# A change to a kernel

A Trainium2 kernel in Tile. Each change is traced through the code before it is run; then its result is given, and at the end why.

## The inputs

The reference program's inputs, by name, type and shape:

~~~text
x: float32 [1, 2048, 256]
ctx_1024: float32 [1, 1601, 256]
mask_BxSxS2_ik0: int32 [1, 2048, 1601]
g_xattn: float32 [2]
g_ffn: float32 [2]
L0_xattn_wq: float32 [256, 256]
L0_xattn_bq: float32 [256]
L0_xattn_wk: float32 [256, 256]
L0_xattn_bk: float32 [256]
L0_xattn_wv: float32 [256, 256]
L0_xattn_bv: float32 [256]
L0_xattn_wo: float32 [256, 256]
L0_xattn_bo: float32 [256]
L0_ffn_w1s: float32 [256, 1024]
L0_ffn_w2s: float32 [256, 1024]
L0_ffn_w3s: float32 [1024, 256]
L0_ffn_W1: float32 [8, 256, 1024]
L0_ffn_W2: float32 [8, 256, 1024]
L0_ffn_W3: float32 [8, 1024, 256]
L0_ffn_Wg: float32 [256, 8]
L1_xattn_wq: float32 [256, 256]
L1_xattn_bq: float32 [256]
L1_xattn_wk: float32 [256, 256]
L1_xattn_bk: float32 [256]
L1_xattn_wv: float32 [256, 256]
L1_xattn_bv: float32 [256]
L1_xattn_wo: float32 [256, 256]
L1_xattn_bo: float32 [256]
L1_ffn_W_gate_router: float32 [256, 8]
L1_ffn_expert_bias: float32 [8]
L1_ffn_Wg: float32 [8, 256, 192]
L1_ffn_Wu: float32 [8, 256, 192]
L1_ffn_Wd: float32 [8, 192, 256]
L1_ffn_Wg_s: float32 [256, 192]
L1_ffn_Wu_s: float32 [256, 192]
L1_ffn_Wd_s: float32 [192, 256]
~~~

## The kernel

This version passes the check below. Parts that the changes do not touch are left out, as marked.

~~~python
from collections import deque
from contextlib import ExitStack
import concourse.bass as bass
import concourse.tile as tile
from concourse import mybir
F32 = mybir.dt.float32
F32R = mybir.dt.float32r
BF16 = mybir.dt.bfloat16
F16 = mybir.dt.float16
I32 = mybir.dt.int32
U32 = mybir.dt.uint32
U8 = mybir.dt.uint8
AF = mybir.ActivationFunctionType
ALU = mybir.AluOpType
AX = mybir.AxisListType
S = 2048
D = 256
H = 16
DK = 16
SK = 1601
NT = S // 128
NQ = S // 512
E = 8
WIN = 512
KR = 49
# ... lines 26 to 29 left out
class Net:
    def __init__(self, ctx, tc, aps, out):
        self.ctx, self.tc, self.nc = ctx, tc, tc.nc
        self.a = aps
        self.out = out
        en = ctx.enter_context
        self.cp = en(tc.tile_pool(name="const", bufs=1))
        self.sp = en(tc.tile_pool(name="sb", bufs=1))
        self.dp = en(tc.tile_pool(name="dr", bufs=1, space=bass.MemoryType.DRAM))
        self.n = 0
        self.phase = en(ExitStack())
        self.lines = {"a": deque(), "p": deque(), "k": deque()}
    def begin(self, na, nb):
        self.phase.close()
        self.pp = self.phase.enter_context(
            self.tc.tile_pool(name=self.nm("ps"), bufs=1, space=bass.MemoryType.PSUM))
        self.wp = self.phase.enter_context(self.tc.tile_pool(name=self.nm("wp"), bufs=1))
        self.na, self.nb = na, nb
    def wb(self, tag, shape, dt=F32, bufs=1):
        return self.wp.tile(shape, dt, tag=tag, name=self.nm(tag), bufs=bufs)
    def nm(self, s):
        self.n += 1
        return f"{s}_{self.n}"
    def sb(self, tag, shape, dt=F32, bufs=1):
        return self.sp.tile(shape, dt, tag=tag, name=self.nm(tag), bufs=bufs)
    def psA(self):
        return self.pp.tile([128, 2, 512], F32, tag="A", name=self.nm("A"), bufs=self.na)
    def psB(self):
        return self.pp.tile([128, 512], F32, tag="B", name=self.nm("B"), bufs=self.nb)
    def dram(self, tag, shape, dt=F32):
        return self.dp.tile(shape, dt, tag=self.nm(tag), name=self.nm(tag))
    def const(self, tag, shape, dt=F32):
        return self.cp.tile(shape, dt, tag=tag, name=tag)
    def slot(self, n=1):
        for name in "apk":
            if n and self.lines[name]:
                self.advance(name)
                n -= 1
    def advance(self, name):
        line = self.lines[name]
        if next(line[0], "end") == "end":
            line.popleft()
    def finish(self, name, gen=None):
        line = self.lines[name]
        while line if gen is None else gen in line:
            self.advance(name)
    def put(self, name, gen):
        self.lines[name].append(gen)
        return gen
    def setup(self):
        nc, a = self.nc, self.a
        self.begin(2, 4)
        self.ident = self.const("ident", [128, 128])
        self.ones = self.const("ones", [128, 128])
        nc.vector.memset(self.ones, 1.0)
        self.xc = self.const("xc", [128, NT, D])
        self.ctxT = self.sb("S", [128, 2, SK])
        cv = a["ctxT"].rearrange("(k p) n -> p k n", p=128)
        xr = self.xin = a["x"].rearrange("b (t p) d -> p (b t) d", p=128)
        blk8f = self.const("blk8f", [128, 8])
        nc.sync.dma_start(self.xc[:, 0:4, :], xr[:, 0:4, :])
        nc.sync.dma_start(self.ident, a["c_ident"])
        nc.sync.dma_start(blk8f, a["c_blk8"])
# ... lines 93 to 110 left out
        nc.sync.dma_start(self.ctt, a["c_ctt"])
        self.iot16 = self.const("iot16", [128, 128], F16)
        nc.vector.tensor_copy(self.iot16, self.iot)
        self.blk8 = self.const("blk8", [128, 8], BF16)
# ... lines 115 to 132 left out
        nc.vector.tensor_scalar(t.bitcast(I32), ve.bitcast(I32), 1, None, ALU.logical_shift_right)
        nc.vector.tensor_scalar(y.bitcast(I32), t.bitcast(I32), -1, 0x5F3759DF, ALU.mult, ALU.add)
        for _ in range(3):
            nc.vector.tensor_tensor(t, y, y, ALU.mult)
            nc.vector.scalar_tensor_tensor(t, t, -0.5, ve, ALU.mult, ALU.mult)
            nc.vector.scalar_tensor_tensor(y, t, 1.5, y, ALU.add, ALU.mult)
        return mv, y
    def ln(self, qc, put, xn_dram=None):
        nc = self.nc
        mv, y = self.ln_stats([self.xc[:, 4 * qc + i, :] for i in range(4)])
        xn = [None] * 4
        def normal(i):
            xn[i] = self.sb("xn", [128, D], bufs=3)
            nc.vector.tensor_scalar(xn[i], self.xc[:, 4 * qc + i, :], mv[:, i, 0:1], y[:, i:i + 1],
                                    ALU.subtract, ALU.mult)
            if xn_dram is not None:
                nc.sync.dma_start(xn_dram[(4 * qc + i) * 128:(4 * qc + i + 1) * 128, :], xn[i])
        for h in range(2):
            for i in (2 * h, 2 * h + 1):
                normal(i)
            yield
            pb = self.psB().rearrange("p (k n) -> p k n", k=2)
            for i in range(2):
                for k in range(2):
                    nc.tensor.transpose(pb[:, k, 128 * i:128 * i + 128],
                                        xn[2 * h + i][:, 128 * k:128 * k + 128], self.ident)
            put(pb, 256 * h)
    def put_plain(self, xnT):
        def put(pb, c0):
            self.nc.vector.tensor_copy(xnT[:, :, c0:c0 + 256], pb)
        return put
    def put_split(self, xh, xl):
        def put(pb, c0):
            self.nc.scalar.copy(xh[:, :, c0:c0 + 256], pb)
            self.nc.vector.tensor_tensor(xl[:, :, c0:c0 + 256], pb,
                                         xh[:, :, c0:c0 + 256].bitcast(F32), ALU.subtract)
        return put
    def attn_weights(self, L, which="qkvo"):
        nc, a = self.nc, self.a
        w = {}
        for nme in which:
            w[nme] = self.sb(f"w{nme}", [128, 2, D], bufs=2 if nme in "kv" else 1)
            nc.sync.dma_start(w[nme], a[f"L{L}_w{nme}T"].rearrange("(k p) e -> p k e", p=128))
            b = "b" + nme
            if nme in "qk":
                w[b] = self.sb(b, [128, 2], bufs=2)
                nc.sync.dma_start(w[b], a[f"L{L}_{b}"])
            else:
                w[b] = self.sb(b, [128, D], bufs=2)
                nc.sync.dma_start(w[b], a[f"L{L}_{b}"].partition_broadcast(128))
# ... lines 183 to 197 left out
    def keys(self, L, w, k0, n):
# ... lines 199 to 205 left out
        def piece(hf, c):
# ... lines 207 to 209 left out
            for k in range(2):
                nc.tensor.matmul(ps[:, :m], w["k"][:, k, 128 * hf:128 * hf + 128],
                                 self.ctxT[:, k, k0 + c0:k0 + c0 + m], start=k == 0, stop=k == 1)
            hi, lo, pn = yield from self.split_rows(ps, m, w["bk"][:, hf:hf + 1])
            nc.vector.tensor_reduce(kmx[:, hf, c:c + 1], pn[0:8, :m], AX.X, ALU.max)
            hs = slice(8 * hf, 8 * hf + 8)
# ... lines 216 to 220 left out
        return kd, kmax, [piece(hf, c) for hf in range(2) for c in range(nck)]
    def query_half(self, L, w, qc, hf, xnT, kmax):
        nc = self.nc
        ps = self.psB()
        for k in range(2):
            nc.tensor.matmul(ps, w["q"][:, k, 128 * hf:128 * hf + 128], xnT[:, k, :],
                             start=k == 0, stop=k == 1)
        hi, lo, pn = yield from self.split_rows(ps, 512, w["bq"][:, hf:hf + 1])
        sh = self.sb("shf", [8, 512], F32R)
        nc.vector.tensor_scalar(sh, pn[0:8, :], kmax[:, hf:hf + 1], -0.505, ALU.add, ALU.mult)
# ... lines 231 to 235 left out
    def query_load(self, n):
        qv = self.qd[n // 2].rearrange("(pr j) r n -> j r pr n", j=2)
        p = 2 * (n % 2)
        for j in range(2):
            self.nc.sync.dma_start(self.q2[n % 3][KR * j:KR * j + KR, j].bitcast(F32),
                                   qv[j, :, p:p + 2])
    def query_tiles(self):
        self.q2 = []
        self.qd = {}
        for i in range(3):
            t = self.sb("q2", [128, 2, 2, 512], F32R, bufs=3)
            self.nc.gpsimd.memset(t.bitcast(F32), 0.0)
            self.q2.append(t)
    def values(self, w, va, c, k0, m, u=None):
# ... lines 250 to 255 left out
        nc.vector.tensor_tensor(va[:m, c, :, 0:DK], v3,
                                w["bv"][:m].rearrange("p (h d) -> p h d", d=DK), ALU.add)
        if u is not None:
            nc.vector.tensor_scalar(va[:m, c, :, 0:DK], va[:m, c, :, 0:DK], u, None, ALU.mult)
            nc.vector.tensor_copy(va[:m, c, :, DK], u.to_broadcast([m, H]))
        return
        yield
    def attention(self, L, w, kmax, keys_of, values_of, chunks, g, per_slot, work):
        nc = self.nc
        sums = self.sb("sums", [128, NT, H], bufs=2)
        ans, waiting = {}, {}
        def ahead(qc):
            xnT = self.sb("xnT", [128, 2, 512], bufs=2)
            yield from self.ln(qc, self.put_plain(xnT))
            yield
            for hf in range(2):
                yield from self.query_half(L, w, qc, hf, xnT, kmax)
                yield
        def load(n):
            while n // 2 not in self.qd:
                self.slot(3)
            self.query_load(n)
        def heads(qc, hg, avs):
            yield
            tp = self.psB()
            for i in range(4):
                nc.tensor.transpose(tp[:, 128 * i:128 * i + 128], avs[:, 128 * i:128 * i + 128],
                                    self.ident)
            t4 = tp.rearrange("p (t h e) -> p t h e", t=4, h=4)
            sm = sums[:, 4 * qc:4 * qc + 4, 4 * hg:4 * hg + 4]
            nc.vector.tensor_scalar(sm, t4[:, :, :, DK], 1e-30, None, ALU.max)
            rc = self.sb("rc", [128, 4, 4], bufs=2)
            nc.vector.reciprocal(rc, sm)
            nc.vector.tensor_tensor(
                ans[qc][:, :, 64 * hg:64 * hg + 64].rearrange("p t (h d) -> p t h d", d=DK),
                t4[:, :, :, 0:DK], rc.unsqueeze(3).to_broadcast([128, 4, 4, DK]), ALU.mult)
        def out(qc):
            an = ans.pop(qc)
            aT = self.sb("xnT", [128, 2, 512], bufs=2)
            for k in range(2):
                yield
                tp = self.psB()
                for i in range(4):
                    nc.tensor.transpose(tp[:, 128 * i:128 * i + 128],
                                        an[:, i, 128 * k:128 * k + 128], self.ident)
                nc.vector.tensor_copy(aT[:, k, :], tp)
            for i in range(4):
                yield
                po = self.psB()
                for k in range(2):
                    nc.tensor.matmul(po[:, :D], aT[:, k, 128 * i:128 * i + 128], w["o"][:, k, :],
                                     start=k == 0, stop=k == 1)
                bo = self.sb("yb", [128, D], bufs=2)
                nc.vector.tensor_tensor(bo, po[:, :D], w["bo"], ALU.add)
                self.add_to(4 * qc + i, bo, g)
        def first():
            self.put("a", ahead(0))
            for n in range(3):
                load(n)
        def rest():
            va = values_of()
            pend = None
            av = None
            def pv():
                nonlocal av
                n, c, m, pts = pend
                if c == 0:
                    av = self.psB()
                for i in range(4):
                    nc.tensor.matmul(av[32 * i:32 * i + 32, :], va[:m, c, 4 * (n % 4) + i, :],
                                     pts[i // 2][:m, i % 2, :], start=c == 0,
                                     stop=c == len(chunks) - 1, skip_group_check=True)
                if c == len(chunks) - 1:
                    if n - 2 in waiting:
                        self.finish("p", waiting.pop(n - 2))
                    avs = self.sb("avs", [128, 512], bufs=2)
                    nc.vector.tensor_copy(avs, av)
                    if n % 4 == 0:
                        ans[n // 4] = self.sb("an", [128, 4, D], bufs=2)
                    waiting[n] = self.put("p", heads(n // 4, n % 4, avs))
                    if n % 4 == 3:
                        self.last_out = self.put("p", out(n // 4))
            for n in range(4 * NQ):
                kt = keys_of(n)
                if n % 4 == 0 and n // 4 + 1 < NQ:
                    self.put("a", ahead(n // 4 + 1))
                work(n)
                for ci, (k0, m) in enumerate(chunks):
                    pts = []
                    for pr in range(2):
                        ps = self.psA()
                        for j in range(2):
                            nc.tensor.matmul(ps[:m, j, :], kt[:2 * KR, pr, k0:k0 + m],
                                             self.q2[n % 3][:2 * KR, j, pr, :],
                                             start=True, stop=True)
                        pt = self.sb("P", [128, 2, 512], bufs=4)
                        nc.scalar.activation(pt[:m], ps[:m], AF.Exp, scale=0.25)
                        pts.append(pt)
                    if pend is not None:
                        pv()
                    pend = (n, ci, m, pts)
                    self.slot(per_slot)
                if n + 3 < 4 * NQ:
                    load(n + 3)
            pv()
            self.put("p", self.sums_bad(sums, L))
        return first, rest
    def sums_bad(self, sums, L):
        nc = self.nc
        s2 = sums.rearrange("p a b -> p (a b)")
        ok = self.sb("xg", [128, NT * H], bufs=2)
        ok2 = self.sb("xg", [128, NT * H], bufs=2)
        nc.vector.tensor_scalar(ok, s2, 1e-25, None, ALU.is_ge)
        nc.vector.tensor_scalar(ok2, s2, 1e25, None, ALU.is_le)
        nc.vector.tensor_tensor(ok, ok, ok2, ALU.mult)
        nc.vector.tensor_reduce(self.flags[:, L:L + 1], ok, AX.X, ALU.min)
        yield
    def attn0(self):
        nc, a = self.nc, self.a
        k0 = SK - WIN
        CH = [(128 * i, 128) for i in range(4)]
        w = self.w0
        kd, kmax, pieces = self.keys(0, w, k0, WIN)
        self.lines["a"].extend(pieces)
        self.query_tiles()
        va = self.wb("W3", [128, 4, H, 32], bufs=2)
        nc.gpsimd.memset(va, 0.0)
        k64 = self.wb("W12", [128, 8, WIN], F32R, bufs=2)
        for c in range(4):
            self.put("k", self.values(w, va, c, k0 + 128 * c, 128, self.u[:, c:c + 1]))
        self.lines["k"].extend(self.kv1())
        def work(n):
            if n % 2:
                self.mask_rows(n // 2)
            if n == 13:
                self.finish("k")
                self.lines["k"].extend(self.ffn0_setup())
                self.put("p", self.ffn0_norm(0))
            if n == 15:
                self.finish("k")
                self.ffn0_weights()
        while self.lines["a"]:
            self.slot(2)
        kv = kd.rearrange("(pr j) r n -> j r pr n", j=2)
# ... lines 400 to 421 left out
    def mask_rows(self, i):
        nc = self.nc
        mi = self.wb("W12", [128, 2, SK], I32, bufs=2)
        nc.gpsimd.dma_start(mi, self.a["mask"][0, 256 * i:256 * i + 256, :].rearrange(
            "(t p) n -> p t n", p=128))
        for t in range(2):
            df = self.sb("shf", [128, SK], U8)
            nc.vector.scalar_tensor_tensor(df, mi[:, t, :], 0, self.mrow, ALU.not_equal,
                                           ALU.not_equal,
                                           accum_out=self.mbad[:, 2 * i + t:2 * i + t + 1])
    def ranks(self, z, wins):
        nc = self.nc
        sh = [128, z.shape[1], E, E]
        za, zb = z.unsqueeze(3).to_broadcast(sh), z.unsqueeze(2).to_broadcast(sh)
        gt = self.sb("sq", sh, BF16, bufs=2)
        ge = self.sb("sq", sh, BF16, bufs=2)
        u = self.ctt[:, 136 + E * (E + 1):].rearrange("p (a b) -> p a b", b=E)
        nc.vector.tensor_tensor(gt, za, zb, ALU.is_gt)
        nc.vector.tensor_tensor(ge, za, zb, ALU.is_ge)
        nc.vector.tensor_tensor(ge, ge, u.unsqueeze(1).to_broadcast(sh), ALU.mult)
        nc.vector.tensor_tensor(gt, gt, ge, ALU.max)
        nc.vector.tensor_reduce(wins, gt, AX.X, ALU.add)
    def chosen(self, wins, n):
        oh = self.sb("rto", [128, NT, E], bufs=3)
        self.nc.vector.tensor_scalar(oh, wins, float(n), None, ALU.is_equal)
        return oh
    def plan(self, ohs, nb):
        nc = self.nc
        if len(ohs) == 2:
            oa = self.sb("rto", [128, NT, E], bufs=3)
            nc.vector.tensor_tensor(oa, ohs[0], ohs[1], ALU.add)
        else:
            oa = ohs[0]
        yield
        pc = self.psB()
        o2 = oa.rearrange("p t e -> p (t e)")
        nc.tensor.matmul(pc[:, 256:257], o2, self.ones[:, 0:1], start=True, stop=True)
        cb = self.sb("rtc", [128, 128])
        nc.vector.tensor_copy(cb, pc[:, 256:257].to_broadcast([128, 128]))
        nc.tensor.matmul(pc[:, 0:128], self.tri, o2, start=True, stop=False)
        nc.tensor.matmul(pc[:, 0:128], cb, self.ctt[:, 0:128], start=False, stop=True)
        nc.tensor.matmul(pc[:, 128:136], cb, self.ctt[:, 128:136], start=True, stop=True)
        ni = self.sb("rti", [128, E], I32)
        nc.vector.tensor_scalar(ni, pc[:, 128:136], 127.0, None, ALU.add)
        nc.vector.tensor_scalar(ni, ni, 7, None, ALU.logical_shift_right)
        bm = self.sb("rtq", [128, E + 1, E], bufs=2)
        nc.vector.tensor_tensor(bm, self.ctt[:, 136:136 + E * (E + 1)].rearrange("p (a b) -> p a b", b=E),
                                ni.unsqueeze(1).to_broadcast([128, E + 1, E]), ALU.mult)
        be = self.sb("rte", [128, E + 1])
        nc.vector.tensor_reduce(be, bm, AX.X, ALU.add)
        g = self.sb("rtg", [128, NT, E])
        nc.vector.scalar_tensor_tensor(g, be[:, 0:E].unsqueeze(1).to_broadcast([128, NT, E]), 128.0,
                                       pc[:, 0:128].rearrange("p (t e) -> p t e", e=E),
                                       ALU.mult, ALU.add)
        tk = self.psB()[:, :nb]
        places = []
        for c, oh in enumerate(ohs):
            gm = self.sb("rtq", [128, NT, E], bufs=2)
            pf = self.sb("rtm", [128, NT], bufs=2)
            nc.vector.tensor_tensor(gm, g, oh, ALU.mult)
            nc.vector.tensor_reduce(pf, gm, AX.X, ALU.add)
            bi = self.sb("rpb", [128, NT], I32, bufs=2)
            nc.vector.tensor_scalar(bi, pf, -1.0, None, ALU.add)
            nc.vector.tensor_scalar(bi, bi, 7, None, ALU.logical_shift_right)
            bf = self.sb("rpf", [128, NT], bufs=2)
            nc.vector.tensor_copy(bf, bi)
            rf = self.sb("rpr", [128, NT], bufs=2)
            nc.vector.scalar_tensor_tensor(rf, bf, -128.0, pf, ALU.mult, ALU.add)
            nc.vector.tensor_scalar(rf, rf, -1.0, None, ALU.add)
            places.append((bf, rf))
        yield
        rows = []
        for c, (bf, rf) in enumerate(places):
            o1 = self.sb("an", [128, NT, 128], F16, bufs=2)
            o3 = self.sb("hl", [128, NT, nb], F16, bufs=2)
            o2 = self.sb("avs", [128, NT, nb], F16, bufs=2)
            sh = [128, NT, nb]
            nc.vector.tensor_tensor(o2, self.iot16[:, 0:nb].unsqueeze(1).to_broadcast(sh),
                                    bf.unsqueeze(2).to_broadcast(sh), ALU.is_equal)
            nc.vector.tensor_tensor(o3, o2, self.ctok.unsqueeze(2).to_broadcast(sh), ALU.mult)
            for h in range(2):
                ts = slice(8 * h, 8 * h + 8)
                nc.vector.tensor_tensor(o1[:, ts], self.iot16.unsqueeze(1).to_broadcast([128, 8, 128]),
                                        rf[:, ts].unsqueeze(2).to_broadcast([128, 8, 128]),
                                        ALU.is_equal)
                for t in range(8 * h, 8 * h + 8):
                    nc.tensor.matmul(tk, o1[:, t], o3[:, t], start=c == 0 and t == 0,
                                     stop=c == len(ohs) - 1 and t == NT - 1)
            rows.append((o1, o2))
            yield
        tok = self.sb("rtok", [128, NB1], I32)[:, :nb]
        nc.vector.tensor_scalar(tok, tk, -1.0, 0.0, ALU.add, ALU.max)
        tf = self.sb("rtt", [128, NB1])[:, :nb]
        nc.vector.tensor_scalar(tf, tk, 0.0, 2.0 * S, ALU.is_equal, ALU.mult)
        dst = self.sb("rtd", [128, NB1], I32)[:, :nb]
        nc.vector.scalar_tensor_tensor(dst, tk, -1.0, tf, ALU.add, ALU.add)
        eb = self.sb("shf", [1, nb, E])
        nc.vector.tensor_tensor(eb, self.iot[0:1, 0:nb].unsqueeze(2).to_broadcast([1, nb, E]),
                                be[0:1, 1:E + 1].unsqueeze(1).to_broadcast([1, nb, E]), ALU.is_ge)
        ef = self.sb("rtf", [1, nb])
        nc.vector.tensor_reduce(ef, eb, AX.X, ALU.add)
        ei = self.sb("rtei", [1, NB1], I32)
        nc.vector.tensor_scalar(ei[:, :nb], ef, 7.0, None, ALU.min)
        self.planned = ei, tok, dst, rows
    def zero_rows(self, t):
        z = self.sb("xn", [128, D], bufs=3)
        self.nc.gpsimd.memset(z, 0.0)
        self.nc.sync.dma_start(t.rearrange("(t p) d -> p t d", p=128),
                               z.unsqueeze(1).to_broadcast([128, NT, D]))
        return t
    def gather(self, xg, xnd, tok, b):
        self.nc.gpsimd.indirect_dma_start(
            out=xg, out_offset=None, in_=xnd,
            in_offset=bass.IndirectOffsetOnAxis(ap=tok[:, b:b + 1].bitcast(U32), axis=0))
    def scatter(self, ys, y, dst, b, op=ALU.bypass):
        self.nc.gpsimd.indirect_dma_start(
            out=ys, out_offset=bass.IndirectOffsetOnAxis(ap=dst[:, b:b + 1].bitcast(U32), axis=0),
            in_=y, in_offset=None, compute_op=op, bounds_check=S - 1, oob_is_err=False)
    def block_input(self, xg):
        nc = self.nc
        tp = self.psB()
        for k in range(2):
            nc.tensor.transpose(tp[:, 128 * k:128 * k + 128], xg[:, 128 * k:128 * k + 128],
                                self.ident)
        xT = self.sb("xgT", [128, 2, 128], bufs=2)
        nc.vector.tensor_copy(xT.rearrange("p k n -> p (k n)"), tp[:, 0:256])
        return xT
    def add_to(self, t, r, g):
        xt = self.xc[:, t, :]
        self.nc.vector.scalar_tensor_tensor(xt, r, g, xt, ALU.mult, ALU.add)
    def logits(self, qc, parts, lg):
        nc = self.nc
        pl = self.psB()
        n = 2 * len(parts)
        for i in range(4):
            for m in range(n):
                x, w = parts[m // 2]
                nc.tensor.matmul(pl[:, E * i:E * i + E], x[:, m % 2, 128 * i:128 * i + 128],
                                 w[:, m % 2, :], start=m == 0, stop=m == n - 1)
        nc.vector.tensor_copy(lg[:, 4 * qc:4 * qc + 4, :].rearrange("p t e -> p (t e)"),
                              pl[:, 0:4 * E])
    def ffn0_setup(self):
# ... lines 564 to 571 left out
        nc.vector.tensor_tensor(f["rl"], wr, f["rh"].bitcast(F32), ALU.subtract)
        f["xnd"] = self.dram("xn0", [S, D])
        f["lg"] = self.sb("lg", [128, NT, E])
        f["wins"] = self.sb("rwin", [128, NT, E])
        f["ys"] = self.zero_rows(self.dram("ys0", [S, D]))
        f["x"] = {}
        def low(i):
            raw = f["raw"] = self.wb("W3", [128, 2048], bufs=2)
            nc.sync.dma_start(raw, a["L0_s"][:, 2048 * i:2048 * i + 2048])
            yield
            for c in range(0, 2048, 512):
                h = self.sb("wk", [128, 512], F32R, bufs=2)
                nc.gpsimd.tensor_copy(h, raw[:, c:c + 512])
                nc.gpsimd.tensor_tensor(f["wl"][:, 2048 * i + c:2048 * i + c + 512],
                                        raw[:, c:c + 512], h.bitcast(F32), ALU.subtract)
        return [low(i) for i in range(3)]
    def ffn0_weights(self):
        f = self.f0
        raw = self.wb("W12", [128, 4096], bufs=2)
        for i in range(2):
            self.nc.sync.dma_start(raw[:, 2048 * i:2048 * i + 2048],
                                   self.a["L0_s"][:, 2048 * i:2048 * i + 2048])
        f["raw"] = [raw[:, 0:2048], raw[:, 2048:], f["raw"]]
    def ffn0_norm(self, qc):
        f = self.f0
        tag = ("hl", "xnT", "P", "P")[qc]
        xh, xl = (self.sb(tag, [128, 2, 512], F32R, bufs=4 if tag == "P" else 2) for _ in range(2))
        yield from self.ln(qc, self.put_split(xh, xl), f["xnd"])
        yield
        self.logits(qc, ((xh, f["rh"]), (xl, f["rh"]), (xh, f["rl"])), f["lg"])
        f["x"][qc] = xh, xl
        ts = slice(4 * qc, 4 * qc + 4)
        self.ranks(f["lg"][:, ts], f["wins"][:, ts])
    def ffn0(self, alone=False):
# ... lines 606 to 609 left out
        wh = [self.sb("q2", [128, 2048], F32R, bufs=3) for _ in range(3)]
# ... lines 611 to 614 left out
        def w12(f, j, k):
            o = 512 * f + 256 * j + 128 * k
            return wh[o // 2048][:, o % 2048:o % 2048 + 128], wl[:, o:o + 128]
        def w3(f):
            o = 4096 + 256 * f
            return wh[2][:, 256 * f:256 * f + 256], wl[:, o:o + 256]
        def shared(qc):
            while qc not in f0["x"]:
                self.advance("p")
            xh, xl = f0["x"].pop(qc)
            pys = [self.psB().rearrange("p (b d) -> p b d", d=D) for _ in range(2)]
            py = [pys[i // 2][:, i % 2, :] for i in range(4)]
            def down(f, gh, gl):
                h, l = w3(f)
                for i in range(4):
                    for n, (gg, ww) in enumerate(((gh, h), (gh, l), (gl, h))):
                        nc.tensor.matmul(py[i], gg[:, 128 * i:128 * i + 128], ww,
                                         start=f == 0 and n == 0 and i % 2 == 0,
                                         stop=f == 7 and n == 2, skip_group_check=True)
            prev = None
            for f in range(8):
                ps = self.psA()
                for j in range(2):
                    n = 0
                    for k in range(2):
                        h, l = w12(f, j, k)
                        for ww, xx in ((h, xh), (h, xl), (l, xh)):
                            nc.tensor.matmul(ps[:, j, :], ww, xx[:, k, :], start=n == 0, stop=n == 5)
                            n += 1
                    self.slot(2)
                if qc == 0 and f == 1 and not alone:
                    self.finish("p", self.last_out)
                gf = self.sb("wv", [128, 512], bufs=2)
                gh = self.sb("wk", [128, 512], F32R, bufs=2)
                gl = self.sb("an", [128, 512], F32R, bufs=2)
                nc.scalar.activation(gf, ps[:, 0, :], AF.Gelu)
                nc.vector.tensor_tensor(gf, gf, ps[:, 1, :], ALU.mult)
                nc.scalar.copy(gh, gf)
                nc.vector.tensor_tensor(gl, gf, gh.bitcast(F32), ALU.subtract)
                if prev:
                    down(*prev)
                prev = f, gh, gl
            down(*prev)
            for i in range(4):
                self.add_to(4 * qc + i, py[i], g)
        def route():
            while 0 in f0["x"] or not f0["done"]:
                yield
            yield from self.plan([self.chosen(f0["wins"], E - 1)], NB0)
        for qc in range(4 if alone else 3):
            self.put("p", self.ffn0_norm(qc + (0 if alone else 1)))
        self.put("p", route())
        f0["done"] = False
        shared(0)
        f0["done"] = True
        shared(1)
        self.finish("p")
        ei, tok, dst, _ = self.planned
        ys, xnd = f0["ys"], f0["xnd"]
        def load(b):
            wt = self.wb("W12", [128, 4096], bufs=2)
            w3 = self.wb("W3", [128, 2048], bufs=2)
            r = nc.sync.value_load(ei[0:1, b:b + 1], min_val=0, max_val=E - 1)
            src = a["L0_r"][bass.ds(r, 1)].rearrange("o p f -> (o p) f")
            nc.sync.dma_start(wt, src[:, 0:4096])
            nc.sync.dma_start(w3, src[:, 4096:])
            return wt, w3
        def hidden(wt, xT, half, gT):
            ps = self.psA()
            for j in range(2):
                for f in range(4):
                    for k in range(2):
                        o = 512 * (4 * half + f) + 256 * j + 128 * k
                        nc.tensor.matmul(ps[:, j, 128 * f:128 * f + 128], wt[:, o:o + 128],
                                         xT[:, k, :], start=k == 0, stop=k == 1)
            ge = self.sb("avs", [128, 512], bufs=2)
            nc.scalar.activation(ge, ps[:, 0, :], AF.Gelu)
            nc.vector.tensor_tensor(gT[:, 512 * half:512 * half + 512], ge, ps[:, 1, :], ALU.mult)
        def project(b, w3, gT):
            py = self.psB()[:, :D]
            for f in range(8):
                nc.tensor.matmul(py, gT[:, 128 * f:128 * f + 128],
                                 w3[:, 256 * f:256 * f + 256], start=f == 0, stop=f == 7)
            yb = self.sb("yb", [128, D], bufs=2)
            nc.scalar.copy(yb, py)
            self.scatter(ys, yb, dst, b)
        def rows(b):
            xg = self.sb("xg", [128, D], bufs=2)
            self.gather(xg, xnd, tok, b)
            return xg
        prev = None
        xT = self.block_input(rows(0))
        for b in range(NB0):
            wt, w3b = load(b)
            gT = self.sb("an", [128, 1024], bufs=2)
            xg = rows(b + 1) if b + 1 < NB0 else None
            hidden(wt, xT, 0, gT)
            xT1 = self.block_input(xg) if b + 1 < NB0 else None
            hidden(wt, xT, 1, gT)
            xT = xT1
            if prev is not None:
                project(*prev)
            prev = (b, w3b, gT)
# ... lines 718 to 732 left out
    def kv1(self):
        nc = self.nc
        self.kd1, self.kmax1, pieces = self.keys(1, self.w1, 0, SK)
        self.vd1 = self.dram("vd1", [len(self.CH1), 128, H * 32])
        def piece(c, k0, m):
            t = self.sb("shf", [128, 1, H, 32])
            nc.gpsimd.memset(t, 0.0)
            nc.vector.tensor_copy(t[:, 0, :, DK], self.ones[:, 0:H])
            yield from self.values(self.w1, t, 0, k0, m)
            nc.sync.dma_start(self.vd1[c, :m, :], t[:m, 0].rearrange("p h e -> p (h e)"))
        return pieces + [piece(c, k0, m) for c, (k0, m) in enumerate(self.CH1)]
    def attn1(self):
# ... lines 745 to 748 left out
        def keys_load(n):
            ks[n] = self.wb("W12", [128, 2, SK], F32R, bufs=2)
            p = 2 * (n % 4)
            for j in range(2):
                nc.sync.dma_start(ks[n][KR * j:KR * j + KR].bitcast(F32), kv[j, :, p:p + 2])
        def keys_of(n):
            if n + 1 < 4 * NQ:
                keys_load(n + 1)
            return ks.pop(n)
        def values_of():
            va = self.sb("S", [128, len(self.CH1), H, 32])
            for c, (k0, m) in enumerate(self.CH1):
                nc.gpsimd.dma_start(va[:m, c].rearrange("p h e -> p (h e)"), self.vd1[c, :m, :])
            return va
        def work(n):
            if n == 4:
                self.ffn1_setup()
            if n % 4 == 1 and n > 4:
                self.put("p", self.ffn1_norm(n // 4 - 1))
        first, rest = self.attention(1, self.w1, self.kmax1, keys_of, values_of, self.CH1,
                                     self.tg[:, 1:2], 1, work)
        def start():
            self.query_tiles()
            first()
        def finish():
            self.begin(3, 2)
            keys_load(0)
            rest()
        return start, finish
    def glu1(self, wt, xT, n, up):
        nc = self.nc
        ps = self.psA()
        pc = self.psB()
        outs = (ps[:, 0, :n], ps[:, 1, :n], pc[:, :n])
        for j in range(3):
            for k in range(2):
                o = 384 * k + 128 * j
                nc.tensor.matmul(outs[j], wt[:, o:o + 128], xT[:, k, :], start=k == 0, stop=k == 1)
        sg = self.sb("avs", [128, 512], bufs=2)
        sg2 = self.sb("hl", [64, 512], bufs=2)
        nc.scalar.activation(sg[:, :n], outs[0], AF.Silu)
        nc.scalar.activation(sg2[:, :n], pc[0:64, :n], AF.Silu)
        nc.vector.tensor_tensor(up[0], sg[:, :n], outs[1], ALU.mult)
        nc.vector.tensor_tensor(up[1], sg2[:, :n], pc[64:128, :n], ALU.mult)
    def down1(self, wt, g0, g1, py):
        nc = self.nc
        nc.tensor.matmul(py, g0, wt[:, 768:1024], start=True, stop=False)
        nc.tensor.matmul(py, g1, wt[0:64, 1024:1280], start=False, stop=True)
    def ffn1_setup(self):
        nc, a = self.nc, self.a
        self.f1 = f = {}
        f["wr"] = self.sb("wr", [128, 2, E])
        nc.sync.dma_start(f["wr"], a["L1_wr"].rearrange("(k p) e -> p k e", p=128))
        f["eb"] = self.sb("ebias", [128, E])
        nc.sync.dma_start(f["eb"], a["L1_eb"].partition_broadcast(128))
        f["xnd"] = self.dram("xn1", [S, D])
        f["lg"] = self.sb("lg", [128, NT, E])
        f["wins"] = self.sb("rwin", [128, NT, E])
        f["sc"] = self.sb("rsc", [128, NT, E])
        f["acc"] = self.zero_rows(self.dram("acc", [S, D]))
        f["x"] = {}
    def ffn1_norm(self, qc, stay=False):
        f, nc = self.f1, self.nc
        x = self.sb("P", [128, 2, 512], bufs=4) if stay else self.sb("xnT", [128, 2, 512], bufs=2)
        yield from self.ln(qc, self.put_plain(x), f["xnd"])
        yield
        self.logits(qc, ((x, f["wr"]),), f["lg"])
# ... lines 816 to 823 left out
        if stay:
            f["x"][qc] = x
        else:
            d = f["x"][qc] = self.dram("xs1", [128, 2, 512])
            nc.sync.dma_start(d, x)
    def ffn1(self, alone=False):
        nc, a = self.nc, self.a
        g = self.tg[:, 3:4]
        f1 = self.f1
        sc, xnd = f1["sc"], f1["xnd"]
        self.begin(2, 4)
        wr = self.wb("wr", [128, E + 1, 1280])
        sw = wr[:, 0]
        nc.sync.dma_start(sw, a["L1_s"])
        early = range(0 if alone else 3)
        for qc in early:
            xnT = self.sb("P", [128, 2, 512], bufs=4)
            nc.sync.dma_start(xnT, f1["x"][qc])
            f1["x"][qc] = xnT
        for e in range(E):
            nc.sync.dma_start(wr[:, e + 1], a["L1_r"][e])
        def shared(qc):
            xnT = f1["x"][qc]
            yield
            g0 = self.sb("xnT", [128, 512], bufs=2)
            g1 = self.sb("wv", [64, 512], bufs=2)
            self.glu1(sw, xnT, 512, (g0, g1))
            yield
            for h in range(2):
                py = self.psB().rearrange("p (b d) -> p b d", d=D)
                for i in range(2):
                    c = slice(256 * h + 128 * i, 256 * h + 128 * i + 128)
                    self.down1(sw, g0[:, c], g1[:, c], py[:, i])
                for i in range(2):
                    self.add_to(4 * qc + 2 * h + i, py[:, i], g)
                yield
            nc.sync.dma_start(self.out[512 * qc:512 * qc + 512, :].rearrange("(t p) d -> p t d", p=128),
                              self.xc[:, 4 * qc:4 * qc + 4, :])
        st = self.sb("S", [128, 6656])
        o1f = [st[:, 2048 * c:2048 * c + 2048].rearrange("p (t r) -> p t r", r=128) for c in range(2)]
        def place(o, i):
            return st[:, o + 256 * i:o + 256 * i + 256]
        def route():
            yield
            ohs = [self.chosen(f1["wins"], E - 1 - c) for c in range(2)]
            yield from self.plan(ohs, NB1)
            ws = []
            for oh in ohs:
                gm = self.sb("rtq", [128, NT, E], bufs=2)
                wj = self.sb("rw", [128, NT], bufs=2)
                nc.vector.tensor_tensor(gm, oh, sc, ALU.mult)
                nc.vector.tensor_reduce(wj, gm, AX.X, ALU.add)
                ws.append(wj)
            den = self.sb("rden", [128, NT])
            nc.vector.tensor_tensor(den, ws[0], ws[1], ALU.add)
            nc.vector.tensor_scalar(den, den, 1e-20, None, ALU.add)
            nc.vector.reciprocal(den, den)
            pw = self.psB()[:, :NB1]
            for c, (o1, o2) in enumerate(self.planned[3]):
                nc.vector.scalar_tensor_tensor(ws[c], ws[c], g, den, ALU.mult, ALU.mult)
                nc.scalar.copy(o1f[c], o1)
                ow = self.sb("hl", [128, NT, NB1], bufs=2)
                nc.vector.tensor_tensor(ow, o2, ws[c].unsqueeze(2).to_broadcast([128, NT, NB1]),
                                        ALU.mult)
                for t in range(NT):
                    nc.tensor.matmul(pw, o1f[c][:, t], ow[:, t], start=c == 0 and t == 0,
                                     stop=c == 1 and t == NT - 1)
            f1["w"] = self.sb("rsw", [128, NB1])
            nc.vector.tensor_copy(f1["w"], pw)
        for qc in range(len(early), NQ):
            self.put("p", self.ffn1_norm(qc, True))
        self.put("p", route())
        for qc in range(NQ):
            self.put("k", shared(qc))
        self.finish("p")
        self.finish("k")
        ei, tok, dst, _ = self.planned
        ahead = 5
        def project(b, wt, g0, g1):
            py = self.psB()
            self.down1(wt, g0, g1, py[:, :D])
            yb = place(5632, b % 4)
            nc.scalar.activation(yb, py[:, :D], AF.Identity, scale=f1["w"][:, b:b + 1])
            odd = b % 2 and b < last
            self.scatter(f1["acc"] if odd else self.out, yb, dst, b, ALU.add)
            if b == last - 1:
                nc.gpsimd.dma_start(out=self.out.rearrange("(p q) d -> p (q d)", p=128),
                                    in_=f1["acc"].rearrange("(p q) d -> p (q d)", p=128),
                                    accum_op=ALU.add, max_dma_last_dim=8192)
        last = NB1 - 3
        prev = None
        for b in range(ahead):
            self.gather(place(4096, b % 6), xnd, tok, b)
        xT = self.block_input(place(4096, 0))
        for b in range(NB1):
            wt = self.sb("q2", [128, 1280], bufs=3)
            r = nc.values_load(ei[0:1, b:b + 1],
                               engines=(mybir.EngineType.Activation, mybir.EngineType.DVE),
                               min_val=0, max_val=E - 1,
                               skip_runtime_bounds_check_because="clamped above")
            src = wr[:, bass.ds(r + 1, 1)].rearrange("p o f -> p (o f)")
            nc.vector.tensor_copy(wt[:, 0:640], src[:, 0:640])
            nc.scalar.copy(wt[:, 640:], src[:, 640:])
            g0 = self.sb("rg0", [128, 128], bufs=2)
            g1 = self.sb("rg1", [64, 128], bufs=2)
            if b + ahead < NB1:
                self.gather(place(4096, (b + ahead) % 6), xnd, tok, b + ahead)
            xT1 = self.block_input(place(4096, (b + 1) % 6)) if b + 1 < NB1 else None
            self.glu1(wt, xT, 128, (g0, g1))
            xT = xT1
            if prev is not None:
                project(*prev)
            prev = (b, wt, g0, g1)
        project(*prev)
    def general_attention(self, L, src, dst, g):
        nc, a, tc = self.nc, self.a, self.tc
        NC = 13
# ... lines 941 to 971 left out
        bias = self.sb("q2", [128, NC * 128], bufs=3)
        nc.vector.memset(bias, 0.0)
        nc.vector.memset(bias[:, SK:], -3e38)
        with tc.For_i(0, NT, 1) as it:
# ... lines 976 to 984 left out
            nc.vector.tensor_scalar(xn, xt, mv[:, 0, 0:1], y[:, 0:1], ALU.subtract, ALU.mult)
            xT = self.sb("xnT", [128, 2, 128], bufs=2)
            qT = self.sb("xgT", [128, 2, 128], bufs=2)
            tp = self.psB()
            for k in range(2):
                nc.tensor.transpose(tp[:, 128 * k:128 * k + 128], xn[:, 128 * k:128 * k + 128],
                                    self.ident)
            nc.vector.tensor_copy(xT.rearrange("p k n -> p (k n)"), tp[:, 0:256])
            pq = self.psB()
            for hf in range(2):
                for k in range(2):
                    nc.tensor.matmul(pq[:, 128 * hf:128 * hf + 128],
                                     w["q"][:, k, 128 * hf:128 * hf + 128], xT[:, k, :],
                                     start=k == 0, stop=k == 1)
                nc.vector.tensor_scalar(qT[:, hf, :], pq[:, 128 * hf:128 * hf + 128],
                                        w["bq"][:, hf:hf + 1], None, ALU.add)
            an = self.sb("an", [128, D], bufs=2)
            for h in range(H):
                hf, r0 = h // 8, 32 * (h % 8 // 2)
                s = self.sb("q2", [128, NC * 128], bufs=3)
# ... lines 1005 to 1017 left out
                pr = self.sb("q2", [128, NC * 128], bufs=3)
# ... lines 1019 to 1038 left out
                nc.vector.tensor_scalar(an[:, DK * h:DK * h + DK], po[:, :DK], m[:, 3:4], None,
                                        ALU.mult)
            aT = self.sb("xnT", [128, 2, 128], bufs=2)
            tp = self.psB()
            for k in range(2):
# ... lines 1044 to 1055 left out
    def again(self):
# ... lines 1057 to 1067 left out
        with tc.If(good < 128):
# ... lines 1069 to 1071 left out
            self.general_attention(0, self.a["x"].rearrange("b s d -> (b s) d"), self.x1d,
                                   self.tg[:, 0:1])
            self.lines["k"].extend(self.ffn0_setup())
            self.finish("k")
            self.ffn0_weights()
            for _ in self.ffn0(True):
# ... lines 1078 to 1083 left out
    def run(self):
        self.setup()
        self.attn0()
        part = self.ffn0()
        next(part)
        start, finish = self.attn1()
        start()
        next(part)
        self.finish("a")
        finish()
        self.ffn1()
        self.again()
# ... lines 1096 to 1112 left out
def layout(inputs):
    import numpy as np
    g = {k: np.asarray(v) for k, v in inputs.items()}
    A = {"x": g["x"], "mask": g["mask_BxSxS2_ik0"], "g_xattn": g["g_xattn"], "g_ffn": g["g_ffn"],
         "ctxT": np.ascontiguousarray(g["ctx_1024"][0].T)}
    for L in range(2):
        for n in "qkvo":
            A[f"L{L}_w{n}T"] = np.ascontiguousarray(g[f"L{L}_xattn_w{n}"].T)
            b = g[f"L{L}_xattn_b{n}"]
            A[f"L{L}_b{n}"] = np.ascontiguousarray(b.reshape(2, 128).T) if n in "qk" else b
    w = np.stack([g["L0_ffn_w1s"].reshape(2, 128, 8, 128), g["L0_ffn_w2s"].reshape(2, 128, 8, 128)])
    A["L0_s"] = np.concatenate([w.transpose(2, 3, 0, 1, 4).reshape(128, 4096),
# ... lines 1125 to 1130 left out
    A["L0_wr"] = g["L0_ffn_Wg"]
    def pack1(gate, up, down):
        n = gate.shape[0]
        gk, uk = gate.reshape(n, 2, 128, F1), up.reshape(n, 2, 128, F1)
        gu = np.concatenate([gk[..., :128], uk[..., :128], gk[..., 128:], uk[..., 128:]], 3)
        dn = np.concatenate([down, np.zeros((n, 64, D), down.dtype)], 1).reshape(n, 2, 128, D)
        return np.ascontiguousarray(np.concatenate(
            [gu.transpose(0, 2, 1, 3).reshape(n, 128, 768),
             dn.transpose(0, 2, 1, 3).reshape(n, 128, 512)], 2))
# ... lines 1140 to 1145 left out
def kernel(**inputs):
    import numpy as np
    import concourse.bacc as bacc
    from concourse.bass_utils import run_bass_kernel_spmd
    arrays = layout(inputs)
    nc = bacc.Bacc("TRN2", target_bir_lowering=False, num_devices=1)
    aps = {n: nc.dram_tensor(n, v.shape, mybir.dt.from_np(v.dtype), kind="ExternalInput").ap()
           for n, v in arrays.items()}
    out = nc.dram_tensor("out_0_dram", (S, D), F32, kind="ExternalOutput").ap()
# ... lines 1155 to 1159 left out
~~~

## The check

Each version is built for the chip and then run in the instruction-level simulator with its race detector on. The run must end, and the outputs must be finite and agree with the reference within bounds. A version can fail by a data race, a semaphore race, a deadlock, NaN or inf, wrong values, a read of memory that it has not written, or a refusal by the build. The simulator fills memory that was never written with NaN and refuses most reads of bytes that still belong to an earlier tile. Tile gives a tile its slot at its first write; tiles of one tag take their slots in the order in which the code first writes them, while other ready work may be reordered; a deadlock over slots is found when the kernel is built.

## Change 1, to the kernel above

~~~diff
--- before.py
+++ after.py
@@ -67,8 +67,16 @@
                 n -= 1
     def advance(self, name):
         line = self.lines[name]
-        if next(line[0], "end") == "end":
+        n = next(line[0], "end")
+        if n == "end":
             line.popleft()
+        return n
+    def finish_over(self, name, fill):
+        while self.lines[name]:
+            n = self.advance(name)
+            for _ in range(1 if n is None else 0 if n == "end" else n):
+                if self.lines[fill]:
+                    self.advance(fill)
     def finish(self, name, gen=None):
         line = self.lines[name]
         while line if gen is None else gen in line:
@@ -150,7 +158,7 @@
         for h in range(2):
             for i in (2 * h, 2 * h + 1):
                 normal(i)
-            yield
+            yield 3 - 3 * h
             pb = self.psB().rearrange("p (k n) -> p k n", k=2)
             for i in range(2):
                 for k in range(2):
@@ -276,7 +284,7 @@
                 self.slot(3)
             self.query_load(n)
         def heads(qc, hg, avs):
-            yield
+            yield 0
             tp = self.psB()
             for i in range(4):
                 nc.tensor.transpose(tp[:, 128 * i:128 * i + 128], avs[:, 128 * i:128 * i + 128],
@@ -293,14 +301,14 @@
             an = ans.pop(qc)
             aT = self.sb("xnT", [128, 2, 512], bufs=2)
             for k in range(2):
-                yield
+                yield 0
                 tp = self.psB()
                 for i in range(4):
                     nc.tensor.transpose(tp[:, 128 * i:128 * i + 128],
                                         an[:, i, 128 * k:128 * k + 128], self.ident)
                 nc.vector.tensor_copy(aT[:, k, :], tp)
             for i in range(4):
-                yield
+                yield 0
                 po = self.psB()
                 for k in range(2):
                     nc.tensor.matmul(po[:, :D], aT[:, k, 128 * i:128 * i + 128], w["o"][:, k, :],
@@ -452,7 +460,7 @@
             nc.vector.tensor_tensor(oa, ohs[0], ohs[1], ALU.add)
         else:
             oa = ohs[0]
-        yield
+        yield 3
         pc = self.psB()
         o2 = oa.rearrange("p t e -> p (t e)")
         nc.tensor.matmul(pc[:, 256:257], o2, self.ones[:, 0:1], start=True, stop=True)
@@ -489,7 +497,7 @@
             nc.vector.scalar_tensor_tensor(rf, bf, -128.0, pf, ALU.mult, ALU.add)
             nc.vector.tensor_scalar(rf, rf, -1.0, None, ALU.add)
             places.append((bf, rf))
-        yield
+        yield 4
         rows = []
         for c, (bf, rf) in enumerate(places):
             o1 = self.sb("an", [128, NT, 128], F16, bufs=2)
@@ -508,7 +516,7 @@
                     nc.tensor.matmul(tk, o1[:, t], o3[:, t], start=c == 0 and t == 0,
                                      stop=c == len(ohs) - 1 and t == NT - 1)
             rows.append((o1, o2))
-            yield
+            yield 1
         tok = self.sb("rtok", [128, NB1], I32)[:, :nb]
         nc.vector.tensor_scalar(tok, tk, -1.0, 0.0, ALU.add, ALU.max)
         tf = self.sb("rtt", [128, NB1])[:, :nb]
@@ -775,7 +783,10 @@
             keys_load(0)
             rest()
         return start, finish
-    def glu1(self, wt, xT, n, up):
+    def glu1(self, *args):
+        for _ in self.glu1_stages(*args):
+            pass
+    def glu1_stages(self, wt, xT, n, up):
         nc = self.nc
         ps = self.psA()
         pc = self.psB()
@@ -784,6 +795,7 @@
             for k in range(2):
                 o = 384 * k + 128 * j
                 nc.tensor.matmul(outs[j], wt[:, o:o + 128], xT[:, k, :], start=k == 0, stop=k == 1)
+            yield
         sg = self.sb("avs", [128, 512], bufs=2)
         sg2 = self.sb("hl", [64, 512], bufs=2)
         nc.scalar.activation(sg[:, :n], outs[0], AF.Silu)
@@ -843,12 +855,12 @@
         for e in range(E):
             nc.sync.dma_start(wr[:, e + 1], a["L1_r"][e])
         def shared(qc):
+            while qc not in f1["x"]:
+                yield
             xnT = f1["x"][qc]
-            yield
             g0 = self.sb("xnT", [128, 512], bufs=2)
             g1 = self.sb("wv", [64, 512], bufs=2)
-            self.glu1(sw, xnT, 512, (g0, g1))
-            yield
+            yield from self.glu1_stages(sw, xnT, 512, (g0, g1))
             for h in range(2):
                 py = self.psB().rearrange("p (b d) -> p b d", d=D)
                 for i in range(2):
@@ -864,11 +876,12 @@
         def place(o, i):
             return st[:, o + 256 * i:o + 256 * i + 256]
         def route():
-            yield
             ohs = [self.chosen(f1["wins"], E - 1 - c) for c in range(2)]
+            f1["ohs"] = ohs
             yield from self.plan(ohs, NB1)
+        def weights():
             ws = []
-            for oh in ohs:
+            for oh in f1["ohs"]:
                 gm = self.sb("rtq", [128, NT, E], bufs=2)
                 wj = self.sb("rw", [128, NT], bufs=2)
                 nc.vector.tensor_tensor(gm, oh, sc, ALU.mult)
@@ -888,6 +901,7 @@
                 for t in range(NT):
                     nc.tensor.matmul(pw, o1f[c][:, t], ow[:, t], start=c == 0 and t == 0,
                                      stop=c == 1 and t == NT - 1)
+                yield
             f1["w"] = self.sb("rsw", [128, NB1])
             nc.vector.tensor_copy(f1["w"], pw)
         for qc in range(len(early), NQ):
@@ -895,10 +909,13 @@
         self.put("p", route())
         for qc in range(NQ):
             self.put("k", shared(qc))
-        self.finish("p")
-        self.finish("k")
+        self.finish_over("p", "k")
+        self.put("k", weights())
         ei, tok, dst, _ = self.planned
         ahead = 5
+        for b in range(ahead):
+            self.gather(place(4096, b % 6), xnd, tok, b)
+        self.finish("k")
         def project(b, wt, g0, g1):
             py = self.psB()
             self.down1(wt, g0, g1, py[:, :D])
@@ -912,8 +929,6 @@
                                     accum_op=ALU.add, max_dma_last_dim=8192)
         last = NB1 - 3
         prev = None
-        for b in range(ahead):
-            self.gather(place(4096, b % 6), xnd, tok, b)
         xT = self.block_input(place(4096, 0))
         for b in range(NB1):
             wt = self.sb("q2", [128, 1280], bufs=3)
~~~

### Trace

1. Hunks, in order.
 - `advance` returns the yielded value; new `finish_over(name, fill)` drains one line and advances the other by that count. No tile is touched.
 - `ln` yields 3, then 0; `heads` and `out` yield 0; `plan` yields 3, 4, 1, 1. These change only interleaving.
 - `glu1` wraps `glu1_stages`, which yields after each `j`. Tags are A, B, avs, hl.
 - `shared` polls `f1["x"]` and uses the staged form. Tags are xnT, wv, B.
 - `route` loses its first yield and its tail; `weights` holds that tail. Tags are rtq, rw, hl, B, with reads of `o1` (an) and `o2` (avs).
 - The main flow is now `finish_over("p", "k")`, `put("k", weights())`, five gathers into "S", `finish("k")`.

2. Return value of `advance`. `next(line[0], "end")` gives `None` for a bare yield, an integer, or "end". The fill counts are 1, that integer, and 0. `slot` and `finish` ignore the value. When the fill line is empty, `if self.lines[fill]` protects it. Sound.

3. `f1["x"]` before reads. In the normal path `early` is 0..2, and its loop reads `f1["x"][qc]`, so norms 0, 1 and 2 must have ended. Entry 3 appears when `ffn1_norm(3, True)` ends. `while qc not in f1["x"]: yield` keeps `shared(3)` behind it. `shared(0)` changes `xc` tiles 0..3 only, while norm 3 reads tiles 12..15. Closed by the poll.

4. What is left in "p" at `ffn1`. The last `pv()` puts heads(3,3) and out(3), then `sums_bad` is put. A heads generator before those may remain, but it yields 0. The line is FIFO, and norm 2 has ended, so everything older than it has too. Then come norm 3 and `route`.

5. Fills counted by hand.
 - heads and out: 0.
 - `sums_bad`: one bare yield, 1 fill (total 1).
 - norm 3: 3, 0, then the bare `yield` gives 1 (total 5). Lines 816 to 823 are left out; the printed twin `ffn0_norm` has no yield there.
 - plan, first yield: 3 (total 8).
 - plan, second yield: 4 (total 12).
 - then rows c=0 are written (`o2` in avs, `o3` in hl, `o1` in an), 1 fill (13).
 - then rows c=1 are written, 1 fill (14).

6. What 12 fills do to "k". One `shared` takes six advances: j=0, j=1, j=2, activations with h=0, h=1, then the output DMA and end. So shared(0) and shared(1) are complete before `o2` of c=0 exists. Fills 13 and 14 run j=0 and j=1 of shared(2), into its psA tile. After `finish_over`, still to be written are j=2 and the rest of shared(2), all of shared(3), and then `weights`.

7. The gathers moved forward. `self.gather(place(4096, b % 6), xnd, tok, b)` writes columns 4096 to 5376 of `st` for b=0..4. `o1f` uses 0 to 4095 and `yb` starts at 5632, so there is no overlap. `tok` is in `self.planned`, set when the plan ended, and `xnd` is a Tile DRAM tile whose writes are tracked. Closed.

8. Do the long-lived `o1` and `o2` conflict with shared? `o1` has tag "an", which neither `shared` nor `weights` allocates. `o2` has tag "avs" with bufs=2, so the two `o2` tiles fill both slots. Their last reader is now `nc.vector.tensor_tensor(ow, o2, ws[c]...)` in `weights`, after shared(2) and shared(3). The next writer of avs is `sg = self.sb("avs", [128, 512], bufs=2)` in shared(2). Its first write, the Silu of `outs[0]`, must wait for `o2` of c=0 to be released, hence for `ow` of c=0. This alone is no deadlock if `ow` can go first, since other ready work may be reordered.

9. Can `ow` of c=0 go first? It has tag "hl", bufs=2. Code order of hl is o3(0), o3(1), sg2 of shared(2), sg2 of shared(3), ow(0), ow(1). First writes within a tag keep that order, so ow(0) needs sg2 of shared(3) to be written first.
 - sg2 of shared(2) reads its `pc`, and its consumer writes `g1` (wv). shared(0)'s g1 is already free, so that part moves without `sg`.
 - sg2 of shared(3) reads `pc[0:64, :n]` of shared(3), a psB tile first written by its j=2 matmuls.

10. Can `pc` of shared(3) be written? Tag B order after the plan is pc(2), py(2,h=0), py(2,h=1), pc(3), py(3,...), and pw. So pc(3) is first written after py(2,0) and py(2,1). py(2,0) is first written by `nc.tensor.matmul(py, g0, wt[:, 768:1024], start=True, stop=False)`, which reads `g0` of shared(2). `g0` is `tensor_tensor(up[0], sg[:, :n], outs[1], ALU.mult)` and needs `sg` of shared(2).

11. The chain closes: sg(2) waits for `o2(0)` to be released; that waits for ow(0); ow(0) follows sg2(3) in hl; sg2(3) needs pc(3); pc(3) follows py(2,0) in B; py(2,0) needs g0(2); g0(2) needs sg(2). No member can start. Free B slots do not help, because the first-write order is what binds.

12. How sensitive is this to the count? If shared(2) had reached its fourth advance before `o2(0)`, only shared(3) would follow. Then sg2(3) would need only pc(3), already behind written py tiles, and ow(0) could go: no cycle. That takes 16 fills before the rows, against 12 counted. Leftover heads and out yield 0, so only four extra bare yields in the omitted lines of norm 3 would reach it.

13. The path with `alone=True`. Norm 0's 4 fills only poll. Norms 1 to 3 give 12 and the plan gives 7 before the rows, so 19 useful advances finish shared(0..2) and one stage of shared(3) by then. Only shared(3)'s `sg` follows the rows, so this path has no such cycle. It does not rescue the main call.

14. Remaining places. "rto" has bufs=3, holding two `ohs` and `oa`, which fits. "P" holds four tiles, which fits. `tk` is first written after the yield of 4, and its accumulation shares its bank with no other tile. `pw` keeps one group across the new yield, and by then "k" holds only `weights`. `project` and its `f1["w"]` come after `finish("k")`. All close.

15. Weighing. The one fault is the slot cycle over avs, hl and B in the main path. It comes from fixed code order, so it holds on every schedule and is met at build, before any data is produced. The forecast is a deadlock; the doubt lies in the omitted lines of `ffn1_norm`.

Verdict before the run: it deadlocks (chance of passing: 10 in 100).

### Result

The version deadlocked.

~~~text
DeadlockException: Deadlock detected!
Tile avs_2346_9660 (needed by I-9662, InstActivation from kernel.py::801) is waiting for a slot of tag 'avs' of pool 'sb' (bufs=2); all of that tag's slots are held by avs_2332_9579, avs_2339_9608.
Tile q2_2398_9879 (needed by I-9885, InstTensorCopy from kernel.py::941) is waiting for a slot of tag 'q2' of pool 'sb' (bufs=3); all of that tag's slots are held by q2_2369_9772, q2_2378_9803, q2_2388_9841.
If the tiles on a line above must be live at the same time, raise bufs= for their tag or give some of them another tag.
  line 1170, in kernel: with tile.TileContext(nc) as tc, ExitStack() as ctx:
~~~

## Trying a fix

Steps 5 to 11 found it: avs_2346_9660 is `sg` of shared(2), and the holders avs_2332_9579 and avs_2339_9608 are `o2` of c=0 and c=1. The q2 line follows downstream. Putting `weights` at the head of "k" lets `ow` read both first.

~~~diff
--- before.py
+++ after.py
@@ -911,5 +911,5 @@
             self.put("k", shared(qc))
         self.finish_over("p", "k")
-        self.put("k", weights())
+        self.lines["k"].appendleft(weights())
         ei, tok, dst, _ = self.planned
         ahead = 5
~~~

The hl order becomes o3(0), o3(1), ow(0), ow(1), then `sg2` of shared(2). Both `ow` writes need only finished plan data, so both `o2` slots free before `sg`. In B, `pw` precedes the unwritten `pc` of shared(2), and no shared tile is needed for it. `advance` keeps `weights` at the head through its yield, so its group stays whole. The suspended shared(2) resumes behind it. The remaining risk is a fault hidden by the deadlock. Chance of passing: 88 in 100.

The patched version passed the check.

The pass confirms that reading `o2` ahead of the remaining shared work removes the cycle; the patched version was not run on a chip. The patch cures the fault and gives up having `weights` after shared(2) and shared(3). `sg` of shared(2) still waits for one `o2` to be released; nothing makes it wait for both. The forecast's "need only finished plan data" is false: `ow` also reads `ws[c]`, which `weights` computes from `sc`.

## Why change 1 failed

The deciding rule, that tiles of one tag are first written in code order, comes from the check's text. The message names only slot shortages; the `hl` and B links are read from the code. Before the change, `route` read `o2` itself, and `finish("p")` completed before `finish("k")`, so no shared chunk came between `o2` and its reader.

On a chip. The build stops while the instructions are being ordered, so no program exists and nothing reaches a chip.

The trace in hindsight. The forecast was right, by the right cause; steps 8 to 11 decided it.

Step 5 leaned on the left-out lines of `ffn1_norm`, and steps 12 and 15 kept that doubt. The printed tile numbers settle it. Between 2332 and 2339 lie six names: the four of one starting `shared` (xnT, wv, A, B), then `o1` and `o3`. After 2339 come six `plan` names, then 2346. Counting on through two shared chunks, `weights` and `block_input` gives 2369 for the first `wt`, the printed `q2_2369_9772`. So the rest of `shared(2)` and all of `shared(3)` remained, as step 6 counted. The patched version leaves that count as it was and moves only `weights`. Neither result tests step 13, on the `alone` path, by itself. Step 1 leaves `rden` and `rsw` out of the tags of `weights`; neither is a link of the cycle.

To carry over. When a change moves a tile's last reader behind other generators, list every tile of the same tag that those generators write first. Then follow the reader's own output tag, and each tag that its first write depends on, PSUM tags included, in code order, to see whether the reader must wait for those generators.
